# Blocked residual adds in the recurrence, re-paced adapter-weight work, and a batch-major layout with engine moves in the gated cumulative phase

A Trainium2 kernel in Tile, reviewed for correctness before it was run.

## The reference

~~~python
import numpy as np
import jax
import jax.numpy as jnp
def _softmax(x, axis=-1):
    return jax.nn.softmax(x, axis=axis)
def _gelu(x):
    return jax.nn.gelu(x, approximate=True)
def _silu(x):
    return jax.nn.silu(x)
def _sigmoid(x):
    return jax.nn.sigmoid(x)
def _layernorm(x, axis=-1, eps=1e-05):
    m = jnp.mean(x, axis=axis, keepdims=True)
    v = jnp.var(x, axis=axis, keepdims=True)
    return (x - m) / jnp.sqrt(v + eps)
def _scatter_add(tgt, idx, src, axis=0):
    return tgt.at[idx].add(src)
def _segment_sum(src, seg, n):
    return jax.ops.segment_sum(src, seg, n)
kernel_name = 'mk_cond_resid_d4_seqx_r4_c06ce8'
def setup_inputs(seed: int=0):
    np.random.seed(seed)
    _w = jnp.asarray
    def _rec_inputs():
        import jax
        import jax.numpy as jnp
        _rk = jax.random.key(seed)
        x = 4.136e-05 + 0.9999 * jax.random.normal(jax.random.fold_in(_rk, 1), (32, 256, 256), jnp.float32)
        _lenS = 256 - jax.random.randint(jax.random.fold_in(_rk, 7), (32,), 0, max(1, 256 // 4) + 1, jnp.int32)
        _lenS2 = 256 - jax.random.randint(jax.random.fold_in(_rk, 8), (32,), 0, max(1, 256 // 4) + 1, jnp.int32)
        cond_1024 = -0.00608245 + 1.00131 * jax.random.normal(jax.random.fold_in(_rk, 11), (32, 256), jnp.float32)
        return (x, cond_1024)
    x, cond_1024 = _rec_inputs()
    def _L0_cond_setup():
        import jax, jax.numpy as jnp
        import numpy as np
        B, T, D_IN, V_IN, E = (64, 128, 256, 256, 256)
        key = jax.random.key(seed)
        ks = jax.random.split(key, 16)
        s = 0.01
        return {'video': jax.random.normal(ks[0], (B, V_IN), jnp.float32), 'seq': jax.random.normal(ks[1], (B, T, D_IN), jnp.float32), 'W_z': jax.random.normal(ks[2], (D_IN, E), jnp.float32) * s, 'U_z': jax.random.normal(ks[3], (E, E), jnp.float32) * s, 'C_z': jax.random.normal(ks[4], (V_IN, E), jnp.float32) * s, 'b_z': jnp.zeros((E,), jnp.float32), 'W_r': jax.random.normal(ks[5], (D_IN, E), jnp.float32) * s, 'U_r': jax.random.normal(ks[6], (E, E), jnp.float32) * s, 'C_r': jax.random.normal(ks[7], (V_IN, E), jnp.float32) * s, 'b_r': jnp.zeros((E,), jnp.float32), 'W': jax.random.normal(ks[8], (D_IN, E), jnp.float32) * s, 'U': jax.random.normal(ks[9], (E, E), jnp.float32) * s, 'C': jax.random.normal(ks[10], (V_IN, E), jnp.float32) * s, 'b': jnp.zeros((E,), jnp.float32)}
    _L0_cond_all = _L0_cond_setup()
    _L0_cond_in = {k: v for k, v in _L0_cond_all.items() if k in ('W_z', 'U_z', 'C_z', 'b_z', 'W_r', 'U_r', 'C_r', 'b_r', 'W', 'U', 'C', 'b')}
    del _L0_cond_all
    def _L1_cond_setup():
        import jax, jax.numpy as jnp
        import numpy as np
        LATENT = 256
        key = jax.random.key(seed)
        k1, k2, k3, k4 = jax.random.split(key, 4)
        B, T, D = (64, 128, LATENT)
        h_t = jax.random.normal(k1, (B, D), dtype=jnp.float32)
        z = jax.random.normal(k2, (B, T, D), dtype=jnp.float32)
        bound = 1.0 / np.sqrt(2 * D)
        W = jax.random.uniform(k3, (D, 2 * D), minval=-bound, maxval=bound, dtype=jnp.float32)
        b = jax.random.uniform(k4, (D,), minval=-bound, maxval=bound, dtype=jnp.float32)
        alpha = jnp.full((D,), 0.1, dtype=jnp.float32)
        return {'h_t': h_t, 'z': z, 'W': W, 'b': b, 'alpha': alpha}
    _L1_cond_all = _L1_cond_setup()
    _L1_cond_in = {k: v for k, v in _L1_cond_all.items() if k in ('W', 'b', 'alpha')}
    del _L1_cond_all
    def _L2_cond_setup():
        import jax, jax.numpy as jnp
        import numpy as np
        EPS = 1e-08
        key = jax.random.key(seed)
        ks = jax.random.split(key, 8)
        B, S, D, H = (8, 512, 256, 256)
        scale = 1.0 / np.sqrt(D)
        return {'input_seq': jax.random.normal(ks[0], (B, S, D), dtype=jnp.float32), 'initial_hidden': jax.random.normal(ks[1], (B, H), dtype=jnp.float32), 'W_f': jax.random.normal(ks[2], (H, D), dtype=jnp.float32) * scale, 'b_f': jnp.zeros((H,), dtype=jnp.float32), 'W_i': jax.random.normal(ks[3], (H, D), dtype=jnp.float32) * scale, 'b_i': jnp.zeros((H,), dtype=jnp.float32), 'W_h': jax.random.normal(ks[4], (H, D), dtype=jnp.float32) * scale, 'b_h': jnp.zeros((H,), dtype=jnp.float32)}
    _L2_cond_all = _L2_cond_setup()
    _L2_cond_in = {k: v for k, v in _L2_cond_all.items() if k in ('W_f', 'b_f', 'W_i', 'b_i', 'W_h', 'b_h')}
    del _L2_cond_all
    def _L3_cond_setup():
        import jax, jax.numpy as jnp
        import numpy as np
        RANK = 8
        LN_EPS = 1e-05
        key = jax.random.key(seed)
        ks = jax.random.split(key, 8)
        B, T, D = (16, 256, 256)
        A = 256
        I = 256
        OUT = D * RANK * 4
        s = 0.02
        return {'x': jax.random.normal(ks[0], (B, T, D), jnp.float32), 'ada_emb': jax.random.normal(ks[1], (B, A), jnp.float32), 'base_up': jax.random.normal(ks[2], (D, D), jnp.float32) * s, 'base_down': jax.random.normal(ks[3], (D, D), jnp.float32) * s, 'ln_gamma': jnp.ones((A,), jnp.float32), 'ln_beta': jnp.zeros((A,), jnp.float32), 'W1': jax.random.normal(ks[4], (A, I), jnp.float32) / np.sqrt(A), 'bias1': jnp.zeros((I,), jnp.float32), 'W2': jax.random.normal(ks[5], (I, OUT), jnp.float32) / np.sqrt(I), 'bias2': jnp.zeros((OUT,), jnp.float32)}
    _L3_cond_all = _L3_cond_setup()
    _L3_cond_in = {k: v for k, v in _L3_cond_all.items() if k in ('base_up', 'base_down', 'ln_gamma', 'ln_beta', 'W1', 'bias1', 'W2', 'bias2')}
    del _L3_cond_all
    return {'x': x, 'cond_1024': cond_1024, 'L0_cond_W_z': _L0_cond_in['W_z'], 'L0_cond_U_z': _L0_cond_in['U_z'], 'L0_cond_C_z': _L0_cond_in['C_z'], 'L0_cond_b_z': _L0_cond_in['b_z'], 'L0_cond_W_r': _L0_cond_in['W_r'], 'L0_cond_U_r': _L0_cond_in['U_r'], 'L0_cond_C_r': _L0_cond_in['C_r'], 'L0_cond_b_r': _L0_cond_in['b_r'], 'L0_cond_W': _L0_cond_in['W'], 'L0_cond_U': _L0_cond_in['U'], 'L0_cond_C': _L0_cond_in['C'], 'L0_cond_b': _L0_cond_in['b'], 'L1_cond_W': _L1_cond_in['W'], 'L1_cond_b': _L1_cond_in['b'], 'L1_cond_alpha': _L1_cond_in['alpha'], 'L2_cond_W_f': _L2_cond_in['W_f'], 'L2_cond_b_f': _L2_cond_in['b_f'], 'L2_cond_W_i': _L2_cond_in['W_i'], 'L2_cond_b_i': _L2_cond_in['b_i'], 'L2_cond_W_h': _L2_cond_in['W_h'], 'L2_cond_b_h': _L2_cond_in['b_h'], 'L3_cond_base_up': _L3_cond_in['base_up'], 'L3_cond_base_down': _L3_cond_in['base_down'], 'L3_cond_ln_gamma': _L3_cond_in['ln_gamma'], 'L3_cond_ln_beta': _L3_cond_in['ln_beta'], 'L3_cond_W1': _L3_cond_in['W1'], 'L3_cond_bias1': _L3_cond_in['bias1'], 'L3_cond_W2': _L3_cond_in['W2'], 'L3_cond_bias2': _L3_cond_in['bias2']}
def reference(x, cond_1024, L0_cond_W_z, L0_cond_U_z, L0_cond_C_z, L0_cond_b_z, L0_cond_W_r, L0_cond_U_r, L0_cond_C_r, L0_cond_b_r, L0_cond_W, L0_cond_U, L0_cond_C, L0_cond_b, L1_cond_W, L1_cond_b, L1_cond_alpha, L2_cond_W_f, L2_cond_b_f, L2_cond_W_i, L2_cond_b_i, L2_cond_W_h, L2_cond_b_h, L3_cond_base_up, L3_cond_base_down, L3_cond_ln_gamma, L3_cond_ln_beta, L3_cond_W1, L3_cond_bias1, L3_cond_W2, L3_cond_bias2):
    import jax
    import jax.numpy as jnp
    def _L0_cond_ref(video, seq, W_z, U_z, C_z, b_z, W_r, U_r, C_r, b_r, W, U, C, b):
        import jax, jax.numpy as jnp
        import numpy as np
        B, T, D_IN, V_IN, E = (64, 128, 256, 256, 256)
        vz = video @ C_z + b_z
        vr = video @ C_r + b_r
        vh = video @ C + b
        xz = jnp.einsum('btd,de->bte', seq, W_z)
        xr = jnp.einsum('btd,de->bte', seq, W_r)
        xh = jnp.einsum('btd,de->bte', seq, W)
        def step(h, xs):
            xzt, xrt, xht = xs
            z = jax.nn.sigmoid(xzt + h @ U_z + vz)
            r = jax.nn.sigmoid(xrt + h @ U_r + vr)
            hh = jnp.tanh(xht + r * h @ U + vh)
            h_new = (1.0 - z) * h + z * hh
            return (h_new, h_new)
        h0 = jnp.zeros((seq.shape[0], U.shape[0]), seq.dtype)
        xs = (jnp.swapaxes(xz, 0, 1), jnp.swapaxes(xr, 0, 1), jnp.swapaxes(xh, 0, 1))
        _, out_t = jax.lax.scan(step, h0, xs)
        return jnp.swapaxes(out_t, 0, 1)
    def _L1_cond_ref(h_t, z, W, b, alpha):
        import jax, jax.numpy as jnp
        import numpy as np
        LATENT = 256
        D = h_t.shape[-1]
        Wh = W[:, :D]
        Wz = W[:, D:]
        leak = 1.0 - alpha
        def step(h, z_t):
            gate = jax.nn.sigmoid(h @ Wh.T + z_t @ Wz.T + b)
            h_new = jnp.tanh(h * leak + gate * z_t)
            return (h_new, h_new)
        _, hs = jax.lax.scan(step, h_t, jnp.swapaxes(z, 0, 1))
        return jnp.swapaxes(hs, 0, 1)
    def _L2_cond_ref(input_seq, initial_hidden, W_f, b_f, W_i, b_i, W_h, b_h):
        import jax, jax.numpy as jnp
        import numpy as np
        EPS = 1e-08
        forget_gate = jax.nn.sigmoid(jnp.einsum('bsd,hd->bsh', input_seq, W_f) + b_f)
        input_gate = jax.nn.sigmoid(jnp.einsum('bsd,hd->bsh', input_seq, W_i) + b_i)
        gate_sum = forget_gate + input_gate + EPS
        forget_norm = forget_gate / gate_sum
        input_norm = input_gate / gate_sum
        candidate = jnp.einsum('bsd,hd->bsh', input_seq, W_h) + b_h
        new_info = input_norm * candidate
        log_ret = jnp.log(forget_norm + EPS)
        log_cumprod = jnp.cumsum(log_ret, axis=1)
        B, _, H = log_cumprod.shape
        padded = jnp.concatenate([jnp.zeros((B, 1, H), dtype=log_cumprod.dtype), log_cumprod], axis=1)
        scaling = jnp.exp(log_cumprod[:, -1:, :] - padded[:, :-1, :])
        hidden = jnp.cumsum(scaling * new_info, axis=1)
        hidden = hidden + jnp.exp(log_cumprod) * initial_hidden[:, None, :]
        return hidden
    def _L3_cond_ref(x, ada_emb, base_up, base_down, ln_gamma, ln_beta, W1, bias1, W2, bias2):
        import jax, jax.numpy as jnp
        import numpy as np
        RANK = 8
        LN_EPS = 1e-05
        B, T, D = x.shape
        R = RANK
        mu = jnp.mean(ada_emb, axis=-1, keepdims=True)
        var = jnp.mean(jnp.square(ada_emb - mu), axis=-1, keepdims=True)
        c = (ada_emb - mu) / jnp.sqrt(var + LN_EPS) * ln_gamma + ln_beta
        h = jax.nn.gelu(c @ W1 + bias1, approximate=False)
        w = h @ W2 + bias2
        a1, b1, a2, b2 = [t.reshape(B, D, R) for t in jnp.split(w, 4, axis=-1)]
        u = jnp.einsum('btd,bdr->btr', x, a2)
        mid = jnp.einsum('btd,dl->btl', x, base_down) + jnp.einsum('btr,blr->btl', u, b2)
        mid = jax.nn.gelu(mid, approximate=False)
        v = jnp.einsum('blr,btl->btr', b1, mid)
        out = jnp.einsum('btl,kl->btk', mid, base_up) + jnp.einsum('bkr,btr->btk', a1, v)
        return x + out
    x = x + _L0_cond_ref(cond_1024, x, L0_cond_W_z, L0_cond_U_z, L0_cond_C_z, L0_cond_b_z, L0_cond_W_r, L0_cond_U_r, L0_cond_C_r, L0_cond_b_r, L0_cond_W, L0_cond_U, L0_cond_C, L0_cond_b)
    x = x + _L1_cond_ref(cond_1024, x, L1_cond_W, L1_cond_b, L1_cond_alpha)
    x = x + _L2_cond_ref(x, cond_1024, L2_cond_W_f, L2_cond_b_f, L2_cond_W_i, L2_cond_b_i, L2_cond_W_h, L2_cond_b_h)
    x = x + _L3_cond_ref(x, cond_1024, L3_cond_base_up, L3_cond_base_down, L3_cond_ln_gamma, L3_cond_ln_beta, L3_cond_W1, L3_cond_bias1, L3_cond_W2, L3_cond_bias2)
    return x
_drawn_inputs = setup_inputs
def setup_inputs(seed=0):
    import zlib
    import numpy as np
    out = dict(_drawn_inputs(seed))
    spreads = {'L0_cond_b_z': (0.0, 2.0),
     'L0_cond_b_r': (0.0, 2.0),
     'L0_cond_b': (0.0, 0.1),
     'L1_cond_alpha': (0.10000000149011612, 0.6),
     'L2_cond_b_f': (0.0, 2.0),
     'L2_cond_b_i': (0.0, 2.0),
     'L2_cond_b_h': (0.0, 2.0),
     'L3_cond_ln_gamma': (1.0, 0.2),
     'L3_cond_ln_beta': (0.0, 0.1),
     'L3_cond_bias1': (0.0, 0.1),
     'L3_cond_bias2': (0.0, 0.1)}
    factors = {'L0_cond_W_z': 6.018,
     'L0_cond_U_z': 44.35,
     'L0_cond_C_z': 8.0,
     'L0_cond_W_r': 64.0,
     'L0_cond_U_r': 64.0,
     'L0_cond_C_r': 56.228,
     'L1_cond_b': 8.0,
     'L2_cond_W_f': 4.16,
     'L2_cond_W_i': 4.186,
     'L3_cond_base_up': 3.98,
     'L3_cond_base_down': 3.858,
     'L2_cond_W_h': 2.77}
    for name, (base, spread) in spreads.items():
        noise = np.random.default_rng([zlib.crc32(name.encode()), seed]).standard_normal(out[name].shape)
        drawn = base * np.exp(spread * noise) if base else spread * noise
        out[name] = jnp.asarray(drawn.astype(out[name].dtype))
    for name, factor in factors.items():
        out[name] = (out[name] * factor).astype(out[name].dtype)
    return out
~~~

## The kernel before

This version passed the check below.

~~~python
from contextlib import ExitStack
import concourse.bass as bass
import concourse.tile as tile
from concourse import mybir
from concourse.masks import make_identity
from concourse._compat import with_exitstack
FP = mybir.dt.float32
BF = mybir.dt.bfloat16
AF = mybir.ActivationFunctionType
ALU = mybir.AluOpType
AX = mybir.AxisListType
PSUM = bass.MemoryType.PSUM
P = 128
B = 32
T = 256
D = 256
NC = D // P
TB = 8
Q = 4
SQ = P // Q
S = D // Q
NB = T // TB
R = 8
GB = 4
NG = B // GB
EPS = 1e-8
VECS = ["l1_alpha", "b_f", "b_i", "b_c", "gamma", "beta", "bias1"]
@with_exitstack
def kernel_body(ctx: ExitStack, tc: tile.TileContext, a, out: bass.AP):
    nc = tc.nc
    const = ctx.enter_context(tc.tile_pool(name="const", bufs=1))
    big = ctx.enter_context(tc.tile_pool(name="big", bufs=1))
    def load_w(pool, name):
        w = pool.tile([P, NC, D], FP, name=f"w_{name}", tag=f"w_{name}")
        nc.sync.dma_start(out=w, in_=a[name].rearrange("(k p) e -> p k e", p=P))
        return w
    ident = const.tile([P, P], FP, name="ident")
    make_identity(nc, ident)
    ones = const.tile([P, T], FP, name="ones")
    nc.gpsimd.memset(ones, 1.0)
    eps_ln = const.tile([P, 1], FP, name="eps_ln")
    nc.gpsimd.memset(eps_ln, 1e-5)
    eps_log = const.tile([P, 1], FP, name="eps_log")
    nc.gpsimd.memset(eps_log, EPS)
    eps_sq = const.tile([P, 1], FP, name="eps_sq")
    nc.gpsimd.memset(eps_sq, EPS * EPS)
    condT = const.tile([P, NC, B], FP, name="condT")
    nc.sync.dma_start(out=condT, in_=a["condT"].rearrange("(k p) b -> p k b", p=P))
    vecs = const.tile([P, len(VECS), NC], FP, name="vecs")
    nc.sync.dma_start(out=vecs, in_=a["vecs"])
    def flat(x):
        return x.rearrange("p c b -> p (c b)")
    def vec(name, c):
        i = VECS.index(name)
        return vecs[:, i, c : c + 1]
    X2 = big.tile([P, NC, B, T], FP, name="X2")
    hyT = const.tile([P, NC, B], FP, name="hyT")
    dram = ctx.enter_context(tc.tile_pool(name="dram", bufs=1, space=bass.MemoryType.DRAM))
    w_ada = dram.tile([B, R * 4 * D], FP, name="w_ada")
    cum_w = []
    adapted = [dram.tile([GB, P, 2, NC * D], FP, name=f"adapted_{g}") for g in range(NG)]
    with ExitStack() as rec:
        rw = rec.enter_context(tc.tile_pool(name="rec_w", bufs=1))
        xp = rec.enter_context(tc.tile_pool(name="rec_x", bufs=3))
        sp = rec.enter_context(tc.tile_pool(name="rec_s", bufs=6))
        def load_wq(name, g):
            w = rw.tile([P, NC, Q, g * S], FP, name=f"w_{name}", tag=f"w_{name}")
            nc.sync.dma_start(out=w, in_=a[name].rearrange("(k p) j n -> p k j n", p=P))
            return w
        w_c = load_wq("C_rzh", 3)
        bias_rows = rw.tile([P, Q, 4 * S], FP, name="bias_rows")
        nc.sync.dma_start(
            out=bias_rows.rearrange("p j n -> p (j n)"), in_=a["bias_rows"].partition_broadcast(P)
        )
        w_x = load_wq("W_rzh", 3)
        xTs = {}
        def load_x(i):
            xTs[i] = xp.tile([P, NC, TB, B], FP, name=f"xT_{i}", tag="xT")
            nc.sync.dma_start(out=xTs[i], in_=a["xT"][:, i])
        load_x(0)
        w_urz = load_wq("U_rz", 2)
        w_uh = load_wq("U_h", 1)
        w_1z = load_wq("l1_Wz", 1)
        w_1h = load_wq("l1_Wh", 1)
        load_x(1)
        cond = rw.tile([B, D], FP, name="cond")
        nc.sync.dma_start(out=cond, in_=a["cond"])
        w_1 = load_w(rw, "W1")
        nw_urz = rw.tile([P, NC, Q, 2 * S], FP, name="nw_urz")
        nc.vector.tensor_scalar(nw_urz, w_urz, -1.0, None, ALU.mult)
        leak = rw.tile([P, NC, B], FP, name="leak")
        for e in range(NC):
            nc.vector.tensor_scalar(
                leak[:, e], ones[:, :B], vec("l1_alpha", e), None, ALU.subtract
            )
        eye4f = rw.tile([P, B], FP, name="eye4f")
        for s in range(1, Q):
            nc.vector.tensor_add(
                eye4f,
                ident[:, 0:B] if s == 1 else eye4f,
                ident[:, s * B : (s + 1) * B],
            )
        eye4 = rw.tile([P, B], BF, name="eye4")
        nc.vector.tensor_copy(eye4, eye4f)
        parts = rw.tile([P, Q, 4 * S], BF, name="parts")
        with ExitStack() as setup:
            vw = setup.enter_context(tc.tile_pool(name="set_v", bufs=1))
            pp = setup.enter_context(tc.tile_pool(name="set_ps", bufs=2, space=PSUM))
            v = vw.tile([P, Q, 4 * S], FP, name="v")
            for half in range(2):
                pv = pp.tile([P, 2, 3 * S], FP, name="pv", tag="pv")
                for s in range(Q):
                    for k in range(NC):
                        nc.tensor.matmul(
                            pv[s * B : (s + 1) * B].rearrange("p j n -> p (j n)"),
                            condT[:, k, :],
                            w_c[:, k, 2 * half : 2 * half + 2, :].rearrange("p j n -> p (j n)"),
                            start=(k == 0),
                            stop=(k == NC - 1),
                        )
                hs = slice(2 * half, 2 * half + 2)
                nc.vector.tensor_add(v[:, hs, 0 : 3 * S], pv, bias_rows[:, hs, 0 : 3 * S])
            nc.vector.tensor_copy(v[:, :, 3 * S :], bias_rows[:, :, 3 * S :])
            nc.vector.memset(parts, 0.0)
            part = vw.tile([P, Q, 4 * S], BF, name="part")
            for s in range(3):
                ss = slice(s * B, (s + 1) * B)
                nc.vector.tensor_copy(part, v)
                nc.vector.tensor_copy(parts[ss], part[ss])
                if s < 2:
                    nc.vector.tensor_sub(v, v, part)
            mu = rw.tile([B, 1], FP, name="mu")
            nc.vector.tensor_reduce(mu, cond, AX.X, ALU.add)
            nc.vector.tensor_scalar(mu, mu, 1.0 / D, None, ALU.mult)
            xc = rw.tile([B, D], FP, name="xc")
            nc.vector.tensor_scalar(xc, cond, mu, None, ALU.subtract)
            sq = rw.tile([B, D], FP, name="sq")
            nc.vector.tensor_mul(sq, xc, xc)
            var = rw.tile([B, 1], FP, name="var")
            nc.vector.tensor_reduce(var, sq, AX.X, ALU.add)
            sd = rw.tile([B, 1], FP, name="sd")
            nc.scalar.activation(sd, var, AF.Sqrt, bias=eps_ln[:B], scale=1.0 / D)
            rs = rw.tile([B, 1], FP, name="rs")
            nc.vector.reciprocal(rs, sd)
            cn = rw.tile([B, D], FP, name="cn")
            nc.vector.tensor_scalar(cn, xc, rs, None, ALU.mult)
            cT = rw.tile([P, NC, B], FP, name="cT")
            for k in range(NC):
                pt = pp.tile([P, B], FP, name="pt", tag="pt")
                nc.tensor.transpose(pt, cn[:, k * P : (k + 1) * P], ident[:B, :B])
                nc.vector.tensor_scalar(
                    cT[:, k, :], pt, vec("gamma", k), vec("beta", k), ALU.mult, ALU.add
                )
            for e in range(NC):
                ph = pp.tile([P, B], FP, name="ph", tag="pt")
                for k in range(NC):
                    nc.tensor.matmul(
                        ph,
                        w_1[:, k, e * P : (e + 1) * P],
                        cT[:, k, :],
                        start=(k == 0),
                        stop=(k == NC - 1),
                    )
                nc.scalar.activation(hyT[:, e, :], ph, AF.Gelu, bias=vec("bias1", e))
        pa = rec.enter_context(tc.tile_pool(name="rec_pa", bufs=2, space=PSUM))
        ax = rec.enter_context(tc.tile_pool(name="aux", bufs=2))
        px = rec.enter_context(tc.tile_pool(name="aux_ps", bufs=4, space=PSUM))
        down = load_w(rw, "base_down")
        up = load_w(rw, "base_upT")
        transfers, products, moves, additions = {}, {}, {}, {}
        def at(when, t, f, *args):
            when.setdefault(t, []).append((f, args))
        CH = 512
        NW = R * 4 * D // (Q * CH)
        def ada_weights(n, t):
            c0 = n * Q * CH
            tiles = {}
            def load():
                w2 = tiles["w2"] = ax.tile([P, NC, Q, CH], FP, name="w2", tag="w2")
                nc.sync.dma_start(
                    out=w2,
                    in_=a["W2"][:, :, c0 : c0 + Q * CH].rearrange("p k (j n) -> p k j n", j=Q),
                )
                b2 = tiles["b2"] = ax.tile([P, CH], FP, name="b2", tag="b2")
                for j in range(Q):
                    nc.sync.dma_start(
                        out=b2[j * B : (j + 1) * B],
                        in_=a["bias2"][c0 + j * CH : c0 + (j + 1) * CH].partition_broadcast(B),
                    )
            def multiply(k):
                if k == 0:
                    tiles["pw"] = px.tile([P, CH], FP, name="pw", tag="px")
                for j in range(Q):
                    nc.tensor.matmul(
                        tiles["pw"][j * B : (j + 1) * B],
                        hyT[:, k, :],
                        tiles["w2"][:, k, j, :],
                        start=(k == 0),
                        stop=(k == NC - 1),
                        skip_group_check=True,
                        tile_position=(0, j * B),
                    )
            def move(half):
                if half == 0:
                    tiles["wn"] = ax.tile([P, CH], FP, name="wn", tag="wn")
                hs = bass.ts(half, CH // 2)
                nc.scalar.copy(tiles["wn"][:, hs], tiles["pw"][:, hs])
            def add(half):
                wn, hs = tiles["wn"], bass.ts(half, CH // 2)
                nc.gpsimd.tensor_add(wn[:, hs], wn[:, hs], tiles["b2"][:, hs])
            def store():
                for j in range(Q):
                    nc.sync.dma_start(
                        out=w_ada[:, c0 + j * CH : c0 + (j + 1) * CH],
                        in_=tiles["wn"][j * B : (j + 1) * B],
                    )
            at(transfers, t - 12, load)
            for k in range(NC):
                at(products, t + k, multiply, k)
            for half in range(2):
                at(moves, t + 2 + half, move, half)
                at(additions, t + 3 + half, add, half)
            at(transfers, t + 5, store)
        A1, B1, A2, B2 = range(4)
        wbs = {}
        def ada_rows(g):
            wb = wbs[g] = ax.tile([P, 4, D], FP, name="wb", tag="wb")
            for j in range(GB):
                nc.sync.dma_start(
                    out=wb[j * SQ : j * SQ + R],
                    in_=w_ada[g * GB + j].rearrange("(r s d) -> r s d", s=4, d=D),
                )
        def ada_matrix(g, m, t):
            left, right, base = ((A2, B2, down), (B1, A1, up))[m]
            pws, ws = [], []
            def multiply(c):
                for j in range(GB):
                    if c == 0:
                        pws.append(px.tile([P, NC, D], FP, name="pw", tag="px"))
                    rows = slice(j * SQ, j * SQ + R)
                    nc.tensor.matmul(
                        pws[j][:, c, :],
                        wbs[g][rows, left, c * P : (c + 1) * P],
                        wbs[g][rows, right, :],
                        start=True,
                        stop=True,
                        tile_position=(j * SQ, 0),
                    )
            def move(c, j):
                if c == 0:
                    ws.append(ax.tile([P, NC, D], FP, name="wm", tag="wm", bufs=6))
                nc.scalar.copy(ws[j][:, c], pws[j][:, c])
            def add(c, j):
                nc.gpsimd.tensor_add(ws[j][:, c], ws[j][:, c], base[:, c])
            def store(j):
                nc.sync.dma_start(
                    out=adapted[g][j, :, m], in_=ws[j].rearrange("p c d -> p (c d)")
                )
            for c in range(NC):
                at(products, t + c, multiply, c)
                for j in range(GB):
                    at(moves, t + 1 + c * GB + j, move, c, j)
                    at(additions, t + 2 + c * GB + j, add, c, j)
            for j in range(GB):
                at(transfers, t + 3 + GB + j, store, j)
        def cum_weights():
            cum_w.extend(load_w(big, name) for name in ("W_f", "W_i", "W_c"))
        at(transfers, 1, cum_weights)
        for n in range(NW):
            ada_weights(n, 20 + 8 * n)
        for g in range(NG):
            at(transfers, 56 + 22 * g, ada_rows, g)
            for m in range(2):
                ada_matrix(g, m, 62 + 22 * g + 11 * m)
        assert max(*transfers, *products, *moves, *additions) < T
        def due(when, t):
            for f, args in when.get(t, ()):
                f(*args)
        def product(ps, cols, hT, w):
            for k in range(NC):
                for j in range(Q):
                    last = nc.tensor.matmul(
                        ps[j * B : (j + 1) * B, cols],
                        hT[:, k, :],
                        w[:, k, j, :],
                        start=False,
                        stop=False,
                        skip_group_check=True,
                        tile_position=(0, j * B),
                    )
            return last
        def after(later, earlier):
            tc.add_manual_dep(
                later.ins,
                earlier.ins.name,
                mybir.DependencyInfo(mybir.DependencyClass.Sync, mybir.DependencyReason.DATA),
                reason="a wait taken early",
            )
        def begin(tag, cols, steps):
            n = cols.stop - cols.start
            ps = pa.tile([P, 512], FP, name=f"p_{tag}", tag=f"p_{tag}")
            for j in range(Q):
                nc.tensor.matmul(
                    ps[j * B : (j + 1) * B, 0 : steps * n].rearrange("p (u n) -> p u n", n=n),
                    eye4,
                    parts[:, j, cols].unsqueeze(1).to_broadcast([P, steps, n]),
                    start=True,
                    stop=False,
                    skip_group_check=True,
                    tile_position=(0, j * B),
                )
            return ps
        U0, U1 = 2, 8
        def cols_0(t, first, last):
            at = t // 2 % U0 * 3 * S
            return slice(at + first * S, at + (last + 1) * S)
        def cols_1(s):
            return slice(s % U1 * S, (s % U1 + 1) * S)
        def step_tile(name, bufs=None):
            return sp.tile([P, NC, B], FP, name=name, tag=name, bufs=bufs)
        def turned(name, src):
            dst = step_tile(name)
            nc.vector.transpose(flat(dst), src)
            return dst
        def x_of(t):
            return xTs[t // TB][:, :, t % TB, :]
        p_0, p_1, x1s = {}, {}, {}
        def project(t):
            if t // 2 % U0 == 0:
                ps = begin("0", slice(0, 3 * S), U0)
                for u in range(U0):
                    p_0[t + 2 * u] = ps
            return product(p_0[t], cols_0(t, 0, 2), x_of(t), w_x)
        with tc.manual_schedule():
            hT = step_tile("hT_init")
            nc.vector.memset(hT, 0.0)
            zhT, h1T = hT, condT
            hlT = step_tile("hlT")
            nc.gpsimd.tensor_mul(hlT, condT, leak)
            project(0)
            late = None
            def finish_1():
                nonlocal h1T, hlT
                s, preT = late
                h1T = step_tile("h1T", 2)
                nc.scalar.activation(h1T, preT, AF.Tanh)
                if s + 1 < T:
                    hlT = step_tile("hlT")
                    nc.gpsimd.tensor_mul(hlT, h1T, leak)
                nc.gpsimd.tensor_add(X2[:, :, :, s], x1s.pop(s), h1T)
            for t in range(T + 1):
                s, run0, run1 = t - 1, t < T, t >= 1
                due(transfers, t)
                if run0 and t % TB == 0 and t // TB + 2 < NB:
                    load_x(t // TB + 2)
                if run0:
                    product(p_0[t], cols_0(t, 0, 1), zhT, w_urz)
                    r = sp.tile([P, S], FP, name="r", tag="r")
                    nc.scalar.activation(r, p_0[t][:, cols_0(t, 0, 0)], AF.Sigmoid)
                    z = sp.tile([P, S], FP, name="z", tag="z")
                    z_done = nc.scalar.activation(z, p_0[t][:, cols_0(t, 1, 1)], AF.Sigmoid)
                if late is not None:
                    finish_1()
                    late = None
                due(additions, t)
                if run1 and s % U1 == 0:
                    ps = begin("1", slice(3 * S, 4 * S), U1)
                    for u in range(U1):
                        p_1[s + u] = ps
                if run0:
                    if t + 1 < T:
                        after(project(t + 1), z_done)
                    rT = turned("rT", r)
                    rhT = step_tile("rhT")
                    nc.vector.tensor_mul(rhT, rT, hT)
                    product(p_0[t], cols_0(t, 2, 2), rhT, w_uh)
                    zT = turned("zT", z)
                    nkT = step_tile("nkT", 2)
                    nc.vector.scalar_tensor_tensor(nkT, zT, 1.0, hT, ALU.subtract, ALU.mult)
                if run1:
                    product(p_1[s], cols_1(s), x1s[s], w_1z)
                    product(p_1[s], cols_1(s), h1T, w_1h)
                due(products, t)
                if run0:
                    if t + 1 < T:
                        product(p_0[t + 1], cols_0(t + 1, 0, 1), nkT, nw_urz)
                    hh = sp.tile([P, S], FP, name="hh", tag="hh")
                    nc.scalar.activation(hh, p_0[t][:, cols_0(t, 2, 2)], AF.Tanh)
                    hhT = turned("hhT", hh)
                    zhT = step_tile("zhT")
                    nc.vector.tensor_mul(zhT, zT, hhT)
                    hT = step_tile("hT")
                    nc.vector.tensor_sub(hT, zhT, nkT)
                    x1s[t] = step_tile("x1T")
                    nc.gpsimd.tensor_add(x1s[t], x_of(t), hT)
                if run1:
                    gt = sp.tile([P, S], FP, name="gt", tag="gt")
                    nc.scalar.activation(gt, p_1[s][:, cols_1(s)], AF.Sigmoid)
                    gT = turned("gT", gt)
                    gzT = step_tile("gzT")
                    nc.vector.tensor_mul(gzT, gT, x1s[s])
                    preT = step_tile("preT")
                    nc.gpsimd.tensor_add(preT, gzT, hlT)
                    late = s, preT
                due(moves, t)
            finish_1()
    gp = ctx.enter_context(tc.tile_pool(name="cum_g", bufs=2))
    ap = ctx.enter_context(tc.tile_pool(name="ad", bufs=4))
    pp = ctx.enter_context(tc.tile_pool(name="cum_ps", bufs=2, space=PSUM))
    def product(tag, w, e, rhs):
        ps = pp.tile([P, 512], FP, name=f"ps_{tag}", tag=f"ps_{tag}")
        for k in range(NC):
            nc.tensor.matmul(
                ps,
                w[:, k, e * P : (e + 1) * P],
                rhs[:, k],
                start=(k == 0),
                stop=(k == NC - 1),
            )
        return ps
    w_f, w_i, w_c = cum_w
    def group_tile(name, bufs=None, cols=T):
        return gp.tile([P, NC, GB, cols], FP, name=name, tag=name, bufs=bufs)
    fs, ss, ms, ccs, ws = {}, {}, {}, {}, {}
    def gates(g, q, e):
        if q == e == 0:
            fs[g], ss[g], ms[g] = group_tile("f"), group_tile("s"), group_tile("m", 3)
        def part(x):
            return x[:, e, 2 * q : 2 * q + 2, :].rearrange("p b t -> p (b t)")
        f, s, m = part(fs[g]), part(ss[g]), part(ms[g])
        b0 = g * GB + 2 * q
        rhs = X2[:, :, b0 : b0 + 2, :].rearrange("p c b t -> p c (b t)")
        nc.scalar.activation(f, product("f", w_f, e, rhs), AF.Sigmoid, bias=vec("b_f", e))
        nc.scalar.activation(m, product("i", w_i, e, rhs), AF.Sigmoid, bias=vec("b_i", e))
        nc.gpsimd.tensor_add(s, f, m)
        pc = product("c", w_c, e, rhs)
        nc.vector.scalar_tensor_tensor(m, pc, vec("b_c", e), m, ALU.add, ALU.mult)
        nc.vector.scalar_tensor_tensor(f, s, EPS, f, ALU.mult, ALU.add)
    def logs(g):
        for e in range(NC):
            nc.scalar.activation(fs[g][:, e], fs[g][:, e], AF.Ln, bias=eps_sq)
            nc.scalar.activation(ss[g][:, e], ss[g][:, e], AF.Ln, bias=eps_log)
    def sums(g, b):
        if b == 0:
            ccs[g], ws[g] = group_tile("cc", cols=T + 1), group_tile("w")
            nc.gpsimd.memset(ccs[g][:, :, :, 0:1], 0.0)
        for e in range(NC):
            nc.vector.tensor_tensor_scan(
                ccs[g][:, e, b, 1 : T + 1], fs[g][:, e, b], ss[g][:, e, b], 0.0,
                ALU.add, ALU.subtract,
            )
        nc.gpsimd.tensor_add(ws[g][:, :, b], ccs[g][:, :, b, 0:T], ss[g][:, :, b])
    def exps(g, b):
        for e in range(NC):
            w, cc = ws[g][:, e, b], ccs[g][:, e, b]
            nc.scalar.activation(w, w, AF.Exp, bias=cc[:, T : T + 1], scale=-1.0)
        cc = ccs[g][:, :, b, 1 : T + 1]
        nc.scalar.activation(cc, cc, AF.Exp)
    def hidden(g, b):
        row = g * GB + b
        w, m = ws[g][:, :, b], ms[g][:, :, b]
        nc.vector.tensor_mul(m, m, w)
        for e in range(NC):
            nc.vector.tensor_tensor_scan(w[:, e], ones, m[:, e], 0.0, ALU.mult, ALU.add)
        for e in range(NC):
            nc.vector.scalar_tensor_tensor(
                w[:, e],
                ccs[g][:, e, b, 1 : T + 1],
                condT[:, e, row : row + 1],
                w[:, e],
                ALU.mult,
                ALU.add,
            )
        nc.gpsimd.tensor_add(X2[:, :, row, :], X2[:, :, row, :], w)
    matrices, mids = {}, {}
    def load_matrices(row):
        wt = matrices[row] = ap.tile([P, 2, NC, D], FP, name="wt", tag="wt")
        nc.sync.dma_start(
            out=wt.rearrange("p m c d -> p m (c d)"), in_=adapted[row // GB][row % GB]
        )
    def times(row, m, src):
        ps = pp.tile([P, NC, T], FP, name="ps_l3", tag="ps_l3")
        for e in range(NC):
            for k in range(NC):
                nc.tensor.matmul(
                    ps[:, e, :],
                    matrices[row][:, m, k, e * P : (e + 1) * P],
                    src[:, k, :],
                    start=(k == 0),
                    stop=(k == NC - 1),
                )
        return ps
    def middle(row):
        ps = times(row, 0, X2[:, :, row, :])
        mids[row] = ap.tile([P, NC, T], FP, name="mid", tag="mid", bufs=5)
        nc.scalar.activation(mids[row], ps, AF.Gelu)
    def last(row):
        ps = times(row, 1, mids.pop(row))
        y = ap.tile([P, NC, T], FP, name="y", tag="y")
        nc.vector.tensor_add(y, ps, X2[:, :, row, :])
        nc.sync.dma_start(out=out[:, row], in_=y)
    with tc.manual_schedule():
        for i in range(NG + 2):
            new, old, done = i < NG, 0 <= i - 1 < NG, 0 <= i - 2
            rows = range((i - 2) * GB, (i - 1) * GB)
            if done:
                for row in rows:
                    load_matrices(row)
            for b in range(GB):
                if new:
                    gates(i, b // NC, b % NC)
                if done:
                    hidden(i - 2, b)
            if done:
                for row in rows:
                    middle(row)
            if old:
                for b in range(GB):
                    sums(i - 1, b)
            nc.scalar.preload_act_table_set("natural_log_exp_and_others")
            if new:
                logs(i)
            if old:
                for b in range(GB):
                    exps(i - 1, b)
            if done:
                for row in rows:
                    last(row)
def _laid_out(v):
    import numpy as np
    v = {k: np.asarray(x) for k, x in v.items()}
    packed = [
        v["L1_cond_alpha"], v["L2_cond_b_f"], v["L2_cond_b_i"], v["L2_cond_b_h"],
        v["L3_cond_ln_gamma"], v["L3_cond_ln_beta"], v["L3_cond_bias1"],
    ]
    w1 = v["L1_cond_W"].T
    w2 = v["L3_cond_W2"].reshape(NC, P, 4, D, R).transpose(1, 0, 4, 2, 3)
    def quarters(*ws):
        cut = [w.reshape(*w.shape[:-1], NC, Q, SQ) for w in ws]
        x = np.stack(cut, axis=-4)
        x = np.moveaxis(x, -2, -4)
        return x.reshape(*x.shape[:-4], Q, len(ws) * S)
    named = {
        "xT": v["x"].reshape(B, NB, TB, NC, P).transpose(4, 1, 3, 2, 0),
        "cond": v["cond_1024"],
        "condT": v["cond_1024"].T,
        "vecs": np.stack(packed).reshape(len(VECS), NC, P).transpose(2, 0, 1),
        "C_rzh": quarters(v["L0_cond_C_r"], v["L0_cond_C_z"], v["L0_cond_C"]),
        "W_rzh": quarters(v["L0_cond_W_r"], v["L0_cond_W_z"], v["L0_cond_W"]),
        "U_rz": quarters(v["L0_cond_U_r"], v["L0_cond_U_z"]),
        "U_h": quarters(v["L0_cond_U"]),
        "l1_Wz": quarters(w1[D:]), "l1_Wh": quarters(w1[:D]),
        "bias_rows": quarters(
            v["L0_cond_b_r"], v["L0_cond_b_z"], v["L0_cond_b"], v["L1_cond_b"]
        ).reshape(-1),
        "W_f": v["L2_cond_W_f"].T, "W_i": v["L2_cond_W_i"].T, "W_c": v["L2_cond_W_h"].T,
        "base_down": v["L3_cond_base_down"], "base_upT": v["L3_cond_base_up"].T,
        "W1": v["L3_cond_W1"],
        "W2": w2.reshape(P, NC, R * 4 * D),
        "bias2": v["L3_cond_bias2"].reshape(4, D, R).transpose(2, 0, 1).reshape(-1),
    }
    return {k: np.ascontiguousarray(x) for k, x in named.items()}
def kernel(**inputs):
    import numpy as np
    import concourse.bacc as bacc
    from concourse.bass_utils import run_bass_kernel_spmd
    nc = bacc.Bacc("TRN2", target_bir_lowering=False, num_devices=1)
    arrays, args = {}, {}
    for name, x in _laid_out(inputs).items():
        arrays[f"in_{name}_dram"] = x
        args[name] = nc.dram_tensor(
            f"in_{name}_dram", x.shape, mybir.dt.from_np(x.dtype), kind="ExternalInput"
        ).ap()
    out = nc.dram_tensor("out_0_dram", (P, B, NC, T), FP, kind="ExternalOutput").ap()
    with tile.TileContext(nc) as tc:
        kernel_body(tc, args, out)
    r = run_bass_kernel_spmd(nc, [arrays], core_ids=[0])
    y = np.asarray(r.results[0]["out_0_dram"]).reshape(P, B, NC, T)
    return np.ascontiguousarray(y.transpose(1, 3, 2, 0)).reshape(B, T, D)
~~~

## The change

The change takes work off GpSimd and cuts instruction counts. In the recurrence, `x1T` and `h1T` are kept in blocks of `XB = 4` steps, so the residual add into `X2` runs once per four steps, and `piece` places the adapter-weight adds on the steps without that larger add. In the cumulative phase, group tiles become batch-major, so both feature chunks of a row form one contiguous run: one scan with a resetting multiplier `anew` replaces two, and `Ln` covers two rows at once. Several adds move from GpSimd to VectorE, and the per-row stages are interleaved so that the engines overlap.

~~~diff
--- before.py
+++ after.py
@@ -22,8 +22,9 @@
 NB = T // TB
 R = 8
 GB = 4
 NG = B // GB
+XB = 4
 EPS = 1e-8
 VECS = ["l1_alpha", "b_f", "b_i", "b_c", "gamma", "beta", "bias1"]
 @with_exitstack
 def kernel_body(ctx: ExitStack, tc: tile.TileContext, a, out: bass.AP):
@@ -35,10 +36,13 @@
         nc.sync.dma_start(out=w, in_=a[name].rearrange("(k p) e -> p k e", p=P))
         return w
     ident = const.tile([P, P], FP, name="ident")
     make_identity(nc, ident)
-    ones = const.tile([P, T], FP, name="ones")
+    ones = const.tile([P, B], FP, name="ones")
     nc.gpsimd.memset(ones, 1.0)
+    anew = const.tile([P, NC, T], FP, name="anew")
+    nc.gpsimd.memset(anew, 1.0)
+    nc.gpsimd.memset(anew[:, :, 0:1], 0.0)
     eps_ln = const.tile([P, 1], FP, name="eps_ln")
     nc.gpsimd.memset(eps_ln, 1e-5)
     eps_log = const.tile([P, 1], FP, name="eps_log")
     nc.gpsimd.memset(eps_log, EPS)
@@ -90,9 +94,9 @@
         nc.vector.tensor_scalar(nw_urz, w_urz, -1.0, None, ALU.mult)
         leak = rw.tile([P, NC, B], FP, name="leak")
         for e in range(NC):
             nc.vector.tensor_scalar(
-                leak[:, e], ones[:, :B], vec("l1_alpha", e), None, ALU.subtract
+                leak[:, e], ones, vec("l1_alpha", e), None, ALU.subtract
             )
         eye4f = rw.tile([P, B], FP, name="eye4f")
         for s in range(1, Q):
             nc.vector.tensor_add(
@@ -169,15 +173,24 @@
         up = load_w(rw, "base_upT")
         transfers, products, moves, additions = {}, {}, {}, {}
         def at(when, t, f, *args):
             when.setdefault(t, []).append((f, args))
+        def piece(first, move, add, *args):
+            t = max(first, piece.next)
+            while t % XB == 1:
+                t += 1
+            at(moves, t - 1, move, *args)
+            at(additions, t, add, *args)
+            piece.next = t + 1
+            return t
+        piece.next = 0
         CH = 512
         NW = R * 4 * D // (Q * CH)
         def ada_weights(n, t):
             c0 = n * Q * CH
             tiles = {}
             def load():
-                w2 = tiles["w2"] = ax.tile([P, NC, Q, CH], FP, name="w2", tag="w2")
+                w2 = tiles["w2"] = ax.tile([P, NC, Q, CH], FP, name="w2", tag="w2", bufs=1)
                 nc.sync.dma_start(
                     out=w2,
                     in_=a["W2"][:, :, c0 : c0 + Q * CH].rearrange("p k (j n) -> p k j n", j=Q),
                 )
@@ -213,15 +226,14 @@
                     nc.sync.dma_start(
                         out=w_ada[:, c0 + j * CH : c0 + (j + 1) * CH],
                         in_=tiles["wn"][j * B : (j + 1) * B],
                     )
-            at(transfers, t - 12, load)
+            at(transfers, t - 7, load)
             for k in range(NC):
                 at(products, t + k, multiply, k)
-            for half in range(2):
-                at(moves, t + 2 + half, move, half)
-                at(additions, t + 3 + half, add, half)
-            at(transfers, t + 5, store)
+            done = [piece(t + 2, move, add, half) for half in range(2)]
+            at(transfers, done[-1] + 1, store)
+            return done[-1] + 1
         A1, B1, A2, B2 = range(4)
         wbs = {}
         def ada_rows(g):
             wb = wbs[g] = ax.tile([P, 4, D], FP, name="wb", tag="wb")
@@ -257,22 +269,25 @@
                     out=adapted[g][j, :, m], in_=ws[j].rearrange("p c d -> p (c d)")
                 )
             for c in range(NC):
                 at(products, t + c, multiply, c)
+            for c in range(NC):
                 for j in range(GB):
-                    at(moves, t + 1 + c * GB + j, move, c, j)
-                    at(additions, t + 2 + c * GB + j, add, c, j)
-            for j in range(GB):
-                at(transfers, t + 3 + GB + j, store, j)
+                    done = piece(t + 1 + c, move, add, c, j)
+                    if c == NC - 1:
+                        at(transfers, done + 1, store, j)
+            return done
         def cum_weights():
             cum_w.extend(load_w(big, name) for name in ("W_f", "W_i", "W_c"))
         at(transfers, 1, cum_weights)
+        t = 20
         for n in range(NW):
-            ada_weights(n, 20 + 8 * n)
+            t = ada_weights(n, t) + 5
         for g in range(NG):
-            at(transfers, 56 + 22 * g, ada_rows, g)
+            at(transfers, t + 1 if g == 0 else t - 8, ada_rows, g)
+            t += 8 if g == 0 else 0
             for m in range(2):
-                ada_matrix(g, m, 62 + 22 * g + 11 * m)
+                t = ada_matrix(g, m, t)
         assert max(*transfers, *products, *moves, *additions) < T
         def due(when, t):
             for f, args in when.get(t, ()):
                 f(*args)
@@ -323,9 +338,15 @@
             nc.vector.transpose(flat(dst), src)
             return dst
         def x_of(t):
             return xTs[t // TB][:, :, t % TB, :]
-        p_0, p_1, x1s = {}, {}, {}
+        p_0, p_1, x1s, h1s = {}, {}, {}, {}
+        def of_block(blocks, name, t):
+            if t % XB == 0:
+                blocks[t // XB] = sp.tile([P, NC, XB, B], FP, name=name, tag=name, bufs=3)
+            return blocks[t // XB][:, :, t % XB, :]
+        def x1T_of(t):
+            return x1s[t // XB][:, :, t % XB, :]
         def project(t):
             if t // 2 % U0 == 0:
                 ps = begin("0", slice(0, 3 * S), U0)
                 for u in range(U0):
@@ -341,14 +362,18 @@
             late = None
             def finish_1():
                 nonlocal h1T, hlT
                 s, preT = late
-                h1T = step_tile("h1T", 2)
+                h1T = of_block(h1s, "h1T", s)
                 nc.scalar.activation(h1T, preT, AF.Tanh)
                 if s + 1 < T:
                     hlT = step_tile("hlT")
                     nc.gpsimd.tensor_mul(hlT, h1T, leak)
-                nc.gpsimd.tensor_add(X2[:, :, :, s], x1s.pop(s), h1T)
+                if s % XB == XB - 1:
+                    x1, h1 = (
+                        x[s // XB].rearrange("p c t b -> p c b t") for x in (x1s, h1s)
+                    )
+                    nc.gpsimd.tensor_add(X2[:, :, :, s + 1 - XB : s + 1], x1, h1)
             for t in range(T + 1):
                 s, run0, run1 = t - 1, t < T, t >= 1
                 due(transfers, t)
                 if run0 and t % TB == 0 and t // TB + 2 < NB:
@@ -377,9 +402,9 @@
                     zT = turned("zT", z)
                     nkT = step_tile("nkT", 2)
                     nc.vector.scalar_tensor_tensor(nkT, zT, 1.0, hT, ALU.subtract, ALU.mult)
                 if run1:
-                    product(p_1[s], cols_1(s), x1s[s], w_1z)
+                    product(p_1[s], cols_1(s), x1T_of(s), w_1z)
                     product(p_1[s], cols_1(s), h1T, w_1h)
                 due(products, t)
                 if run0:
                     if t + 1 < T:
@@ -390,16 +415,15 @@
                     zhT = step_tile("zhT")
                     nc.vector.tensor_mul(zhT, zT, hhT)
                     hT = step_tile("hT")
                     nc.vector.tensor_sub(hT, zhT, nkT)
-                    x1s[t] = step_tile("x1T")
-                    nc.gpsimd.tensor_add(x1s[t], x_of(t), hT)
+                    nc.gpsimd.tensor_add(of_block(x1s, "x1T", t), x_of(t), hT)
                 if run1:
                     gt = sp.tile([P, S], FP, name="gt", tag="gt")
                     nc.scalar.activation(gt, p_1[s][:, cols_1(s)], AF.Sigmoid)
                     gT = turned("gT", gt)
                     gzT = step_tile("gzT")
-                    nc.vector.tensor_mul(gzT, gT, x1s[s])
+                    nc.vector.tensor_mul(gzT, gT, x1T_of(s))
                     preT = step_tile("preT")
                     nc.gpsimd.tensor_add(preT, gzT, hlT)
                     late = s, preT
                 due(moves, t)
@@ -416,63 +440,63 @@
                 rhs[:, k],
                 start=(k == 0),
                 stop=(k == NC - 1),
             )
-        return ps
+        return ps.rearrange("p (b t) -> p b t", t=T)
     w_f, w_i, w_c = cum_w
     def group_tile(name, bufs=None, cols=T):
-        return gp.tile([P, NC, GB, cols], FP, name=name, tag=name, bufs=bufs)
+        return gp.tile([P, GB, NC, cols], FP, name=name, tag=name, bufs=bufs)
     fs, ss, ms, ccs, ws = {}, {}, {}, {}, {}
     def gates(g, q, e):
         if q == e == 0:
             fs[g], ss[g], ms[g] = group_tile("f"), group_tile("s"), group_tile("m", 3)
         def part(x):
-            return x[:, e, 2 * q : 2 * q + 2, :].rearrange("p b t -> p (b t)")
+            return x[:, 2 * q : 2 * q + 2, e, :]
         f, s, m = part(fs[g]), part(ss[g]), part(ms[g])
         b0 = g * GB + 2 * q
         rhs = X2[:, :, b0 : b0 + 2, :].rearrange("p c b t -> p c (b t)")
         nc.scalar.activation(f, product("f", w_f, e, rhs), AF.Sigmoid, bias=vec("b_f", e))
         nc.scalar.activation(m, product("i", w_i, e, rhs), AF.Sigmoid, bias=vec("b_i", e))
-        nc.gpsimd.tensor_add(s, f, m)
+        nc.vector.tensor_add(s, f, m)
+        nc.vector.scalar_tensor_tensor(f, s, EPS, f, ALU.mult, ALU.add)
         pc = product("c", w_c, e, rhs)
         nc.vector.scalar_tensor_tensor(m, pc, vec("b_c", e), m, ALU.add, ALU.mult)
-        nc.vector.scalar_tensor_tensor(f, s, EPS, f, ALU.mult, ALU.add)
     def logs(g):
-        for e in range(NC):
-            nc.scalar.activation(fs[g][:, e], fs[g][:, e], AF.Ln, bias=eps_sq)
-            nc.scalar.activation(ss[g][:, e], ss[g][:, e], AF.Ln, bias=eps_log)
+        for q in range(GB // 2):
+            for x, eps in ((fs[g], eps_sq), (ss[g], eps_log)):
+                x = x[:, 2 * q : 2 * q + 2].rearrange("p b c t -> p (b c t)")
+                nc.scalar.activation(x, x, AF.Ln, bias=eps)
     def sums(g, b):
         if b == 0:
             ccs[g], ws[g] = group_tile("cc", cols=T + 1), group_tile("w")
             nc.gpsimd.memset(ccs[g][:, :, :, 0:1], 0.0)
         for e in range(NC):
             nc.vector.tensor_tensor_scan(
-                ccs[g][:, e, b, 1 : T + 1], fs[g][:, e, b], ss[g][:, e, b], 0.0,
+                ccs[g][:, b, e, 1 : T + 1], fs[g][:, b, e], ss[g][:, b, e], 0.0,
                 ALU.add, ALU.subtract,
             )
-        nc.gpsimd.tensor_add(ws[g][:, :, b], ccs[g][:, :, b, 0:T], ss[g][:, :, b])
+        nc.vector.tensor_add(ws[g][:, b], ccs[g][:, b, :, 0:T], ss[g][:, b])
     def exps(g, b):
         for e in range(NC):
-            w, cc = ws[g][:, e, b], ccs[g][:, e, b]
+            w, cc = ws[g][:, b, e], ccs[g][:, b, e]
             nc.scalar.activation(w, w, AF.Exp, bias=cc[:, T : T + 1], scale=-1.0)
-        cc = ccs[g][:, :, b, 1 : T + 1]
+        cc = ccs[g][:, b, :, 1 : T + 1]
         nc.scalar.activation(cc, cc, AF.Exp)
     def hidden(g, b):
         row = g * GB + b
-        w, m = ws[g][:, :, b], ms[g][:, :, b]
+        w, m = ws[g][:, b], ms[g][:, b]
         nc.vector.tensor_mul(m, m, w)
-        for e in range(NC):
-            nc.vector.tensor_tensor_scan(w[:, e], ones, m[:, e], 0.0, ALU.mult, ALU.add)
+        nc.vector.tensor_tensor_scan(flat(w), flat(anew), flat(m), 0.0, ALU.mult, ALU.add)
         for e in range(NC):
             nc.vector.scalar_tensor_tensor(
                 w[:, e],
-                ccs[g][:, e, b, 1 : T + 1],
+                ccs[g][:, b, e, 1 : T + 1],
                 condT[:, e, row : row + 1],
                 w[:, e],
                 ALU.mult,
                 ALU.add,
             )
-        nc.gpsimd.tensor_add(X2[:, :, row, :], X2[:, :, row, :], w)
+        nc.vector.tensor_add(X2[:, :, row, :], X2[:, :, row, :], w)
     matrices, mids = {}, {}
     def load_matrices(row):
         wt = matrices[row] = ap.tile([P, 2, NC, D], FP, name="wt", tag="wt")
         nc.sync.dma_start(
@@ -506,26 +530,26 @@
             if done:
                 for row in rows:
                     load_matrices(row)
             for b in range(GB):
+                if done:
+                    hidden(i - 2, b)
                 if new:
                     gates(i, b // NC, b % NC)
-                if done:
-                    hidden(i - 2, b)
             if done:
                 for row in rows:
                     middle(row)
-            if old:
-                for b in range(GB):
-                    sums(i - 1, b)
             nc.scalar.preload_act_table_set("natural_log_exp_and_others")
             if new:
                 logs(i)
-            if old:
-                for b in range(GB):
+            for b in range(GB):
+                if old:
+                    sums(i - 1, b)
                     exps(i - 1, b)
+                if done and b >= 2:
+                    last(rows[b - 2])
             if done:
-                for row in rows:
+                for row in rows[2:]:
                     last(row)
 def _laid_out(v):
     import numpy as np
     v = {k: np.asarray(x) for k, x in v.items()}
~~~

## The check

The check is the build for the chip, then a run in the instruction-level simulator with its race detector on. The run must end, and the outputs must be finite and agree with the reference within bounds. The ways it can end:

A. it passes
B. a data race: two accesses to the same memory (SBUF, PSUM or DRAM) that nothing orders, a PSUM bank conflict among them
C. a semaphore race: a wait that different increments can meet, or an increment or clear that is not ordered with a wait and can change what the wait sees
D. deadlock or hang: instructions wait on each other for ever, whether the build finds the cycle, the simulator stops, or the run times out
E. NaN or inf turns up in an output or on the way
F. wrong values: finite, but they differ from the reference by more than the check allows
G. a read of memory that was never written or still holds another tile's data, or an access out of bounds
H. the build refuses the kernel: no space, an operand or instruction that the hardware rules do not allow, or a check of the builder such as low-precision accumulation
I. the chip stops the program with an error

## The review, before the run

**Block tiles `x1T`, `h1T` (3 slots each).** `x1T` block k is first written at trip 4k. It is last read by `finish_1` for s = 4k+3, which runs at trip 4k+5. The slot is needed again at trip 4k+12. `h1T` block k is first written at trip 4k+2 and last read at trip 4k+5, by the `X2` add and by `product(p_1[s], cols_1(s), h1T, w_1h)`. All four slices are written before the whole-block read under `if s % XB == XB - 1`. The call after the loop has s = 255, so columns 252:256 of `X2` are written. The rearranged operands match `X2[:, :, :, s + 1 - XB : s + 1]` as [P, 2, 32, 4]. That is three free dimensions; the Trainium skill's page "DVE: scalar operands, raw-bit mode, write accounting and state across instructions" describes a layout of three 3-D patterns. This is the widest new access pattern.

**`w2` with one slot.** Multiplies for n = 0..3 fall at 20/21, 29/30, 38/39 and 48/49. Loads fall at 13, 22, 31 and 41, each after the previous tile's last multiply in program order. `b2` and `wn` keep two slots and are released well before reuse. Stores are at 24, 33, 43 and 52; `ada_rows(0)` is at 58, and the dependency through `w_ada` is tracked.

**`piece` ordering.** The move is at the end of trip t-1 and the add in trip t after `finish_1`. Stores are issued at the start of a trip after the last add. In `ada_weights` the first move is at t+1, after `multiply(1)` of that trip.

**Least trusted place: `ada_matrix` PSUM.** The first move can now run at the end of trip t, before `multiply(1)` at t+1 writes the other half of the same bank. The old code moved only after both multiplies. The Trainium skill's page "PSUM — Partial Sum Buffer" says that overlapping accesses by two engines to one bank and quadrant collide, even in disjoint columns. Two things order the pair. Dependencies are tracked per bank within a tile. Independently, `after(project(t + 1), z_done)` makes PE wait for a `z` activation that follows the move in ACT's queue, and this comes before `due(products, t)`. The `start=True` of the second multiply clears bits, not data, so later moves of chunk 0 stay valid, as before.

**`px`, `wm`, `wb`.** The next matrix starts at `done`; the last move of the old one is at `done - 1`, so all four `px` banks are free in program order. A `wm` slot (6) is reused at least six pieces after the piece that allows its store. `wb` (2) for group g is loaded after group g-2's last multiply. The 128 matrix pieces run from 66 to 235, with the last store at 236, so the assertion below 256 holds.

**Cumulative phase slots.** `f` and `s` (2) are last read in `sums` one iteration before reuse. `m` (3) spans i-2 to i. `cc` and `w` (2) are reallocated in `sums(i - 1, 0)`, after every `hidden` of the iteration. PSUM remains four tags of two banks. `last(rows[b - 2])` plus `rows[2:]` covers all four rows once.

**Math.** `anew` is 1 except at t = 0 of each chunk, so the flattened scan restarts at chunk 1; initial 0.0 serves chunk 0. All three operands flatten contiguously. `f` is updated after `s`, and neither needs the later `m`. Both `Exp` biases are read before `cc` is overwritten. The new indices `[:, b, e]` agree in every function, and `product` reshapes to [P, 2, 256] to match `part`.

**Space.** The recurrence saves 16 KiB on `w2` and adds about 5 KiB. The second phase adds about 1.1 KiB, reaching roughly 200,000 bytes per partition against about 208 KiB. `ones` at [P, B] has only the `leak` use left.

**Order.** Every wait points backwards in manual program order, so no cycle appears across PE, ACT, VectorE, GpSimd and the sync queue.

Chances: A 0.92, B 0.02, C 0.005, D 0.015, E 0.005, F 0.01, G 0.01, H 0.01, I 0.005.
Forecast: A

## The result

The version passed the check. It also gave the right result on a Trainium2 chip.

## An earlier try

An earlier version of this change was refused by the build:

~~~text
ValueError: Not enough space for pool "aux" with 60 kb per partition, max_allocated=0 in MemoryType.SB. There was 56.75 kb per partition left
  Pool allocated at kernel.py:170
  line 600, in kernel: kernel_body(tc, args, out)
~~~

From that version to this one:

~~~diff
--- before.py
+++ after.py
@@ -189,7 +189,7 @@
             c0 = n * Q * CH
             tiles = {}
             def load():
-                w2 = tiles["w2"] = ax.tile([P, NC, Q, CH], FP, name="w2", tag="w2")
+                w2 = tiles["w2"] = ax.tile([P, NC, Q, CH], FP, name="w2", tag="w2", bufs=1)
                 nc.sync.dma_start(
                     out=w2,
                     in_=a["W2"][:, :, c0 : c0 + Q * CH].rearrange("p k (j n) -> p k j n", j=Q),
@@ -227,7 +227,7 @@
                         out=w_ada[:, c0 + j * CH : c0 + (j + 1) * CH],
                         in_=tiles["wn"][j * B : (j + 1) * B],
                     )
-            at(transfers, t - 12, load)
+            at(transfers, t - 7, load)
             for k in range(NC):
                 at(products, t + k, multiply, k)
             done = [piece(t + 2, move, add, half) for half in range(2)]
@@ -281,7 +281,7 @@
         at(transfers, 1, cum_weights)
         t = 20
         for n in range(NW):
-            t = ada_weights(n, t) + 1
+            t = ada_weights(n, t) + 5
         for g in range(NG):
             at(transfers, t + 1 if g == 0 else t - 8, ada_rows, g)
             t += 8 if g == 0 else 0
~~~

## Which parts matter

Each of these was run through the same check:

- the change without its part at lines 179 to 274 (from `w2 = tiles["w2"] = ax.tile([P, NC, Q, CH], FP, name="w2", tag="w2")`) of the kernel before: was refused by the build ("ValueError: Not enough space for pool "aux" with 60 kb per partition, max_allocated=0 in MemoryType.SB. There was 56.75 kb per partition left /   Pool allocated at kernel.py:170 /   line 598, in kernel: kernel_body(tc, args, out)")
- the change without its part at lines 394 to 429 (from `x1s[t] = step_tile("x1T")`) of the kernel before: was refused by the build ("IndexError: too many indices for AP: access pattern is 3-dimensional, but 4 were indexed /   line 601, in kernel: kernel_body(tc, args, out) /   line 406, in kernel_body: product(p_1[s], cols_1(s), x1T_of(s), w_1z)")

## Why

**SBUF space in the recurrence.** This is the resource question that the runs decide. Pool "aux" holds `w2` at 16 KiB a slot, `b2` 2 KiB × 2, `wn` 2 KiB × 2, `wb` 4 KiB × 2 and `wm` 2 KiB × 6. With two `w2` slots that is 60 kb, the figure in the refusal, against 56.75 kb left. The change itself took about 5 KiB: `x1T` and `h1T` grew from 2 KiB together to 6 KiB, and `anew` net of the shorter `ones` adds about 1.1 KiB. `bufs=1` on `w2` lowers the pool to 44 kb. Leaving out lines 179 to 274 restores the second slot and brings back the same refusal.

**One `w2` slot and the schedule.** With one slot, each load has to wait for the previous tile's last multiply. `at(transfers, t - 7, load)` with `ada_weights(n, t) + 5` puts the loads at trips 13, 22, 31 and 41, and the last multiplies at 21, 30, 39 and 49. The margin is one trip at its smallest. With `+ 4`, the second load would fall in trip 21, where `due(transfers, t)` precedes `due(products, t)`. The write would then ask for a slot that a later read still holds (not run).

**Blocks of four steps.** `x1T` block k is first written at trip 4k and last read at trip 4k+5, by `finish_1` for s = 4k+3. Three slots put reuse at trip 4k+12. With one slot, block k+1 would be wanted at trip 4k+4, before that last read (not run). Writer and readers have to change together: leaving out lines 394 to 429 keeps the three-dimensional `step_tile("x1T")` under a four-index read and gives the `IndexError`. The same lines also hold part of the batch-major layout, but the build stopped before reaching it, so that run shows the shape dependence and nothing about timing or that layout.

**PSUM halves in `ada_matrix`.** The first `move(0, j)` can now run at the end of trip t, before `multiply(1)` at t+1 writes the other half of the same bank. Tile serialises same-bank pairs of two engines within a tile. In addition `after(project(t + 1), z_done)` makes PE wait in trip t+1 for a ScalarE instruction queued after that move, before `due(products, t)`. No run removes either ordering.

**Four `px` banks.** Each matrix after the first starts at the trip `done` returned by the previous one, whose last move is at the end of trip `done - 1`.

**Resetting scan.** `flat(anew)` multiplies the running state by 0 at the first step of chunk 1, so chunk 0's sum does not carry over. Omitting `nc.gpsimd.memset(anew[:, :, 0:1], 0.0)` would leak chunk 0's total into chunk 1 and give finite wrong values (not run). `w` and `m` are contiguous per row in the batch-major layout. `cc` has T + 1 columns and is never flattened across chunks.

**Second-phase reuse.** With two slots, `sums(i - 1, 0)` needs `cc` and `w` of group i - 3 released, and their last reads, in `hidden(i - 3, b)`, were one iteration earlier. `f` and `s` were last read one iteration earlier.

**Not settled.** The evidence does not show whether three block slots or the `t % XB == 1` skip are needed for correctness, nor whether the change is faster.

## On a chip

A simulator pass alone does not prove that ScalarE and TensorE never meet in one PSUM bank and quadrant on silicon, where the Trainium skill's page "PSUM — Partial Sum Buffer" says a collision raises an error and corrupts data. Here the reported run on a Trainium2 chip gave the right result, so no such corruption showed in the run made; other inputs and the speed are not shown.

## The review in hindsight

The forecast was right. The step that carried most was working the trips out with numbers. "Loads fall at 13, 22, 31 and 41, each after the previous tile's last multiply in program order" is enough to make a single `w2` slot usable, and the earlier refusal shows that the second slot could not be kept beside the change's other tiles.

The space line, "saves 16 KiB on `w2` and adds about 5 KiB", was also the right comparison: a kernel that already fitted, plus a net saving. It agrees with the 60 kb and 56.75 kb of the tool's message.

Naming the `ada_matrix` PSUM half as the least trusted place was sound. It was closed by two orderings, one of them a quoted line.

One real flaw is small. The three-free-dimension add into `X2` was supported with a page on the Vector engine's instruction layouts, while the code issues it as `nc.gpsimd.tensor_add`. That page did not cover the instruction; the build's acceptance did.

## What to carry to other kernels

When a change grows small tiles, add up every pool that is open at the same time: here about 5 KiB of new tiles made an untouched 60 kb pool miss by 3.25 kb. When a slot count is then cut, list the trip of each load beside the trip of the previous tile's last read, counting the order of the phases inside a trip. When a per-step tile becomes a block tile, change its writer and all its readers together; the left-out run shows the build refusing a reader that no longer matched the tile's shape.
